# A change to a kernel

A Trainium2 kernel in Tile. Each change is traced through the code before it is run; then its result is given, and at the end why.

## The inputs

From the reference program:

~~~python
kernel_name = 'mk_perceiver_d1_seqx_r2_31ae89'
~~~

The reference program's inputs, by name, type and shape:

~~~text
x: float32 [16, 128, 512]
ctx_1024: float32 [16, 2048, 512]
L0_attn_Wq_down: float32 [512, 1024]
L0_attn_Wk_down: float32 [512, 1024]
L0_attn_Wv_down: float32 [512, 1024]
L0_attn_Wq_up_c: float32 [64, 16]
L0_attn_Wq_up_e: float32 [64, 16]
L0_attn_Wk_up_c: float32 [64, 16]
L0_attn_Wk_up_e: float32 [64, 16]
L0_attn_Wv_up: float32 [64, 32]
L0_attn_Wc: float32 [512, 512]
L0_ffn_Wr: float32 [8, 512]
L0_ffn_A: float32 [8, 64, 512]
L0_ffn_Bw: float32 [8, 512, 64]
~~~

## The kernel

This version passes the check below.

~~~python
import math
from contextlib import ExitStack
import numpy as np
import concourse.bass as bass
import concourse.tile as tile
from concourse import bacc, mybir
from concourse._compat import with_exitstack
from concourse.bass_utils import run_bass_kernel_spmd
F32 = mybir.dt.float32
F32R = mybir.dt.float32r
AF = mybir.ActivationFunctionType
ALU = mybir.AluOpType
AX = mybir.AxisListType
PSUM = bass.MemoryType.PSUM
DRAM = bass.MemoryType.DRAM
P = 128
B, S, V, D = 16, 128, 2048, 512
H, L, DH = 16, 64, 32
DE = DH // 2
E, R = 8, 64
KC = D // P
VC = V // 512
HC = H // 4
GB = 4
EPS = 1e-5
SCALE = 1.0 / math.sqrt(DH)
NEG = -1e30
C_ID, C_MASK, C_COS, C_SIN, C_RANK = 0, 128, 256, 272, 288
C_N = 296
POOL_T = (3, 7)
POOL_N = (3, 7)
AHEAD = 2
def constants():
    c = np.zeros((P, C_N), np.float32)
    c[:, C_ID : C_ID + P] = np.eye(P)
    c[:, C_MASK : C_MASK + P] = np.where(np.tril(np.ones((S, S), bool)), 0.0, NEG)
    inv = (1.0 / np.float32(10000.0) ** (np.arange(0, DE, 2, dtype=np.float32) / DE)).astype(np.float32)
    freqs = np.arange(S, dtype=np.float32)[:, None] * inv[None, :]
    emb = np.concatenate((freqs, freqs), axis=-1)
    c[:, C_COS : C_COS + DE] = np.cos(emb)
    c[:, C_SIN : C_SIN + DE] = np.sin(emb) * np.tile(np.array([-1.0, 1.0], np.float32), DE // 2)
    c[:, C_RANK : C_RANK + E] = np.arange(E, 0, -1)
    return c
class Split:
    def __init__(self, hi, lo):
        self.hi, self.lo = hi, lo
    def __getitem__(self, at):
        return Split(self.hi[at], self.lo[at])
    def flat(self, pattern):
        return Split(self.hi.rearrange(pattern), self.lo.rearrange(pattern))
@with_exitstack
def perceiver_block(ctx: ExitStack, tc: tile.TileContext, io: dict, out: bass.AP):
    nc = tc.nc
    const = ctx.enter_context(tc.tile_pool(name="const", bufs=1))
    sb = ctx.enter_context(tc.tile_pool(name="sb", bufs=1))
    ps = ctx.enter_context(tc.tile_pool(name="ps", bufs=1, space=PSUM))
    dram = ctx.enter_context(tc.tile_pool(name="dram", bufs=1, space=DRAM))
    BUFS = {
        "stage": 4, "ctx_hi": 5, "ctx_lo": 5, "sc": 2,
        "pT_hi": 2, "pT_lo": 2, "x": 2, "h": 1, "h1": 1, "hT_hi": 1, "hT_lo": 1, "hT1_hi": 1, "hT1_lo": 1, "x1": 3, "f2k": 2, "vv": 2,
        "qk": 1, "qT_hi": 1, "qT_lo": 1, "att": 3, "aT": 2,
    }
    def new(tag, shape, name, dt=F32):
        return sb.tile(shape, dt, tag=tag, name=name, bufs=BUFS.get(tag, 2))
    PBUFS = {
        "sc": 2, "trB": 1, "av": 1, "tr": 2, "acc": 2}
    def bank(tag, name):
        return ps.tile([P, 512], F32, tag=tag, name=name, bufs=PBUFS[tag])
    def new_split(tag, shape, name):
        return Split(
            new(f"{tag}_hi", shape, f"{name}_hi", F32R), new(f"{tag}_lo", shape, f"{name}_lo", F32R)
        )
    def split(dst, src, low=None):
        nc.scalar.copy(dst.hi, src)
        (low or nc.vector).tensor_tensor(dst.lo, src, dst.hi.bitcast(F32), ALU.subtract)
    def product(acc, a, b, start, stop):
        nc.tensor.matmul(acc, a.hi, b.hi, start=start, stop=False)
        nc.tensor.matmul(acc, a.hi, b.lo, start=False, stop=False)
        nc.tensor.matmul(acc, a.lo, b.hi, start=False, stop=stop)
    cst = const.tile([P, C_N], F32, name="cst")
    nc.sync.dma_start(cst, io["consts"])
    ident = cst[:, C_ID : C_ID + P]
    mask = cst[:, C_MASK : C_MASK + S]
    mhalf = const.tile([P, 1], F32, name="mhalf")
    nc.gpsimd.memset(mhalf, -0.5)
    kb = Split(
        const.tile([P, HC, 4, S], F32R, name="kb_hi"), const.tile([P, HC, 4, S], F32R, name="kb_lo")
    )
    nc.gpsimd.memset(kb.hi.bitcast(F32), 0.0)
    nc.gpsimd.memset(kb.lo.bitcast(F32), 0.0)
    spill = dram.tile([B, S, D], F32, name="spill")
    rest_of = dram.tile([B, S, D], F32, name="rest_of")
    w_r = const.tile([P, KC, E], F32, name="w_r")
    nc.gpsimd.dma_start(w_r, io["WrT"].rearrange("(c p) n -> p c n", p=P))
    def small(n, tag, name, parts=P):
        return new(tag, [parts, n], name)
    def layernorm(src, name, tag="h"):
        stats = small(6, "stats", f"st_{name}")
        nc.vector.bn_stats(stats, src)
        mv = small(2, "mv", f"mv_{name}")
        nc.vector.bn_aggr(mv, stats)
        rstd = small(1, "rstd", f"rs_{name}")
        nc.gpsimd.tensor_scalar_add(rstd, mv[:, 1:2], EPS)
        nc.gpsimd.tensor_tensor(rstd, rstd, mhalf, ALU.pow)
        h = new(tag, [P, D], f"h_{name}")
        nc.vector.tensor_scalar(h, src, mv[:, 0:1], rstd, ALU.subtract, ALU.mult)
        return h
    def turned(src, name, at=0, tag="tr"):
        tr = bank(tag, f"tr_{name}")
        for c in range(4):
            nc.tensor.transpose(
                tr[:, c * P : (c + 1) * P], src[:, at + c * P : at + (c + 1) * P], ident
            )
        return tr
    def blocks(tr):
        return tr.rearrange("p (c t) -> p c t", c=4)
    w = {}
    def load_weights():
        for n in "qkvc":
            w[n] = Split(
                const.tile([P, KC, D], F32R, name=f"w_{n}_hi", tag=f"w_{n}_hi", bufs=1),
                const.tile([P, KC, D], F32R, name=f"w_{n}_lo", tag=f"w_{n}_lo", bufs=1),
            ) if n != "c" else None
        ups = {}
        for n in "qkv":
            up = ups[n] = const.tile([P, 2 * DH], F32, name=f"up_{n}")
            nc.gpsimd.memset(up, 0.0)
            for j in range(2):
                rows, at = slice(j * L, (j + 1) * L), j * DH
                if n == "v":
                    nc.gpsimd.dma_start(up[rows, at : at + DH], io["Wv_up"])
                else:
                    nc.gpsimd.dma_start(up[rows, at : at + DE], io[f"W{n}_up_c"])
                    nc.gpsimd.dma_start(up[rows, at + DE : at + DH], io[f"W{n}_up_e"])
        for n in "qkv":
            down = []
            for g, part in enumerate(("hi", "lo")):
                t = const.tile([P, 4, D], F32, tag=f"w_c_{part}", name=f"down_{n}_{g}", bufs=1)
                nc.sync.dma_start(
                    t, io[f"W{n}_downT"][g * 512 : (g + 1) * 512].rearrange("(a p) c -> p a c", p=P)
                )
                down.append(t)
            yield
            for c in range(KC):
                fold = bank("acc", f"fold_{n}_{c}")
                for pair in range(H // 2):
                    nc.tensor.matmul(
                        fold[:, pair * 2 * DH : (pair + 1) * 2 * DH],
                        down[pair // 4][:, pair % 4, c * P : (c + 1) * P],
                        ups[n],
                        start=True,
                        stop=True,
                    )
                split(w[n][:, c, :], fold)
                yield
        w["c"] = Split(
            const.tile([P, KC, D], F32R, name="w_c_hi", tag="w_c_hi", bufs=1),
            const.tile([P, KC, D], F32R, name="w_c_lo", tag="w_c_lo", bufs=1),
        )
        for i in range(2):
            t = new("stage", [P, 2, D], f"wc_{i}")
            nc.sync.dma_start(t, io["Wc"].rearrange("(c p) n -> p c n", p=P)[:, 2 * i : 2 * i + 2])
            split(w["c"][:, 2 * i : 2 * i + 2, :], t)
        yield
    class Stream:
        def __init__(self, tag, source, pool_parts):
            self.tag, self.source, self.pool_parts = tag, source, pool_parts
            self.ready, self.n = {}, 0
        def get(self, k):
            while self.n < min(k + 1 + AHEAD, 2 * VC * B):
                i = self.n
                t = new("stage", [P, 2, 512], f"{self.tag}_st_{i}")
                nc.sync.dma_start(t, self.source(*divmod(i, 2 * VC)))
                s = new_split("ctx", [P, 2, 512], f"{self.tag}_{i}")
                split(s, t, nc.gpsimd if i % (2 * VC) in self.pool_parts else None)
                self.ready[i] = s
                self.n += 1
            return self.ready.pop(k)
    def source_T(b, i):
        v, half = divmod(i, 2)
        return io["ctxT"][b, half * 256 : (half + 1) * 256, v * 512 : (v + 1) * 512].rearrange(
            "(c p) n -> p c n", p=P
        )
    def source_N(b, i):
        return io["ctx"][b, i * 256 : (i + 1) * 256].rearrange("(j p) d -> p j d", p=P)
    stream_T = Stream("ctxT", source_T, POOL_T)
    stream_N = Stream("ctx", source_N, POOL_N)
    state, tokens, heads = {}, {}, {}
    def scores(b):
        x = new("x", [P, D], f"x_{b}")
        nc.sync.dma_start(x, io["x"][b])
        h = layernorm(x, f"1_{b}", "h1")
        yield
        hT = new_split("hT1", [P, KC, S], f"hT1_{b}")
        split(hT, blocks(turned(h, f"1_{b}", 0, "trB")))
        yield
        sc = []
        mx = small(VC, "mx", f"mx_{b}")
        for v in range(VC):
            acc = bank("sc", f"psc_{b}_{v}")
            if v % 2 == 0:
                sc.append(new("sc", [P, 1024], f"sc_{b}_{v}"))
            for half in range(2):
                ct = stream_T.get((b * VC + v) * 2 + half)
                for j in range(2):
                    c = 2 * half + j
                    product(acc, hT[:, c, :], ct[:, j, :], c == 0, c == KC - 1)
                if half == 1:
                    nc.vector.tensor_scalar(
                        sc[-1][:, v % 2 * 512 : (v % 2 + 1) * 512], acc, 1.0, None, ALU.mult, ALU.max,
                        accum_out=mx[:, v : v + 1],
                    )
                yield
        nm = small(1, "nm", f"nm_{b}")
        nc.vector.tensor_reduce(nm, mx, AX.X, ALU.max, negate=True)
        parts = small(2, "parts", f"parts_{b}")
        for i in range(2):
            nc.scalar.activation(sc[i], sc[i], AF.Exp, bias=nm, accum_out=parts[:, i : i + 1])
        den = small(1, "den", f"den_{b}")
        nc.gpsimd.tensor_tensor(den, parts[:, :1], parts[:, 1:], ALU.add)
        rden = small(1, "rden", f"rden_{b}")
        nc.vector.reciprocal(rden, den)
        state[b] = (sc, rden)
        yield
    def gather(b):
        sc, rden = state.pop(b)
        def turn(v):
            pT = new_split("pT", [P, 4, P], f"pT_{b}_{v}")
            split(pT, blocks(turned(sc[v // 2], f"p_{b}_{v}", v % 2 * 512, "trB")))
            return pT
        acc = bank("av", f"av_{b}")
        ahead = turn(0)
        yield
        for v in range(VC):
            now = ahead
            if v == VC - 1:
                x = new("x", [P, D], f"xx_{b}")
                nc.sync.dma_start(x, io["x"][b])
            for half in range(2):
                ct = stream_N.get((b * VC + v) * 2 + half)
                for j in range(2):
                    n = 2 * half + j
                    product(
                        acc, now[:, n, :], ct[:, j, :],
                        v == 0 and n == 0, v == VC - 1 and n == 3,
                    )
                if half == 0 and v + 1 < VC:
                    ahead = turn(v + 1)
                yield
        x1 = new("x1", [P, D], f"x1_{b}")
        nc.vector.scalar_tensor_tensor(x1, acc, rden, x, ALU.mult, ALU.add)
        tokens[b] = x1
        yield
    def project(b):
        x1 = tokens.pop(b)
        h = layernorm(x1, f"2_{b}")
        hT = new_split("hT", [P, KC, S], f"hT2_{b}")
        yield
        split(hT, blocks(turned(h, f"2_{b}")))
        yield
        qk = new("qk", [P, 2, D], f"qk_{b}")
        vv = new("vv", [P, D], f"vv_{b}")
        for i, n in enumerate("qkv"):
            acc = bank("acc", f"{n}_{b}")
            for c in range(KC):
                product(acc, hT[:, c, :], w[n][:, c, :], c == 0, c == KC - 1)
                if c == 1:
                    yield
            nc.scalar.copy(vv if n == "v" else qk[:, i, :], acc)
            if n == "k":
                e = qk.rearrange("p i (h f) -> p (i h) f", f=DH)[:, :, DE:]
                rot = new("f2k", [P, 2 * H, DE], f"rot_{b}")
                for odd in range(2):
                    nc.gpsimd.tensor_tensor(
                        rot[:, :, odd::2],
                        e[:, :, 1 - odd :: 2],
                        cst[:, None, C_SIN + odd : C_SIN + DE : 2].to_broadcast([P, 2 * H, DE // 2]),
                        ALU.mult,
                    )
                nc.vector.tensor_tensor(
                    e, e, cst[:, None, C_COS : C_COS + DE].to_broadcast([P, 2 * H, DE]), ALU.mult
                )
                nc.vector.tensor_tensor(e, e, rot, ALU.add)
            yield
        qT = new_split("qT", [P, HC, S], f"qT_{b}")
        split(qT, blocks(turned(qk[:, 0, :], f"q_{b}")))
        kT = blocks(turned(qk[:, 1, :], f"k_{b}"))
        for j in range(4):
            rows = slice(j * DH, (j + 1) * DH)
            split(kb[rows, :, j, :], kT[rows])
        heads[b] = (x1, qT, vv)
        yield
    def attend(b):
        x1, qT, vv = heads.pop(b)
        nmx = small(H, "nmx", f"nmx_{b}")
        sm = small(H, "sm", f"sm_{b}")
        rsm = small(H, "rsm", f"rsm_{b}")
        atts = []
        for c in range(HC):
            acc = bank("acc", f"pss_{b}_{c}")
            product(acc, qT[:, c, :], kb[:, c].flat("p h t -> p (h t)"), True, True)
            att = new("att", [P, 4, S], f"att_{b}_{c}")
            hs = slice(4 * c, 4 * c + 4)
            for i in range(4):
                nc.vector.tensor_tensor_reduce(
                    att[:, i, :], acc[:, i * S : (i + 1) * S], mask, 1.0, -3e38, ALU.add, ALU.max,
                    accum_out=nmx[:, 4 * c + i : 4 * c + i + 1],
                )
            nc.vector.tensor_scalar_mul(nmx[:, hs], nmx[:, hs], -SCALE)
            for i in range(4):
                at = 4 * c + i
                nc.scalar.activation(
                    att[:, i, :], att[:, i, :], AF.Exp,
                    bias=nmx[:, at : at + 1], scale=SCALE, accum_out=sm[:, at : at + 1],
                )
            nc.vector.reciprocal(rsm[:, hs], sm[:, hs])
            nc.gpsimd.tensor_tensor(
                att, att, rsm[:, hs, None].to_broadcast([P, 4, S]), ALU.mult
            )
            atts.append(att)
            yield
        acc = bank("acc", f"y_{b}")
        for c in range(HC):
            aT = new("aT", [P, 4, S], f"aT_{b}_{c}")
            nc.scalar.copy(
                aT, blocks(turned(atts[c].rearrange("p h t -> p (h t)"), f"a_{b}_{c}"))
            )
            for j in range(4):
                at = c * P + j * DH
                nc.tensor.matmul(
                    acc[j * DH : (j + 1) * DH, c * P : (c + 1) * P],
                    vv[:, at : at + DH], aT[:, j, :], start=True, stop=True,
                )
            yield
        yT = new_split("hT", [P, HC, S], f"yT_{b}")
        split(yT, blocks(acc))
        acc = bank("acc", f"o_{b}")
        yield
        for c in range(HC):
            product(acc, yT[:, c, :], w["c"][:, c, :], c == 0, c == HC - 1)
        x2 = new("f2k", [P, D], f"x2_{b}")
        nc.vector.tensor_tensor(x2, acc, x1, ALU.add)
        nc.gpsimd.dma_start(spill[b], x2)
        yield
    def load_experts():
        for n, key in (("a", "AT"), ("b", "BT")):
            w[n] = []
            for i in range(2):
                t = new("stage", [P, 2, D], f"w{n}_{i}")
                nc.sync.dma_start(t, io[key].rearrange("(c p) n -> p c n", p=P)[:, 2 * i : 2 * i + 2])
                s = new_split("ctx", [P, 2, D], f"w_{n}_{i}")
                split(s, t)
                w[n].append(s)
        yield
    def prepare(b0):
        shape = [P, KC, GB, S]
        n = "kq"[b0 // GB % 2]
        hT = Split(
            const.tile(shape, F32R, tag=f"w_{n}_hi", name=f"hT3_hi_{b0}", bufs=1),
            const.tile(shape, F32R, tag=f"w_{n}_lo", name=f"hT3_lo_{b0}", bufs=1),
        )
        first = small(KC * GB, "first", f"first_{b0}")
        for g in range(GB):
            x2 = new("x", [P, D], f"x3_{b0}_{g}")
            nc.sync.dma_start(x2, spill[b0 + g])
            h = layernorm(x2, f"3_{b0}_{g}", "h1")
            r = new("hT1_hi", [P, D], f"res_{b0}_{g}")
            nc.gpsimd.tensor_tensor(r, x2, h, ALU.add)
            nc.sync.dma_start(rest_of[b0 + g], r)
            split(hT[:, :, g, :], blocks(turned(h, f"3_{b0}_{g}", 0, "trB")))
            yield
        first = first.rearrange("p (c g) -> p c g", c=KC)
        nc.gpsimd.tensor_tensor(
            first, hT.hi[:, :, :, 0].bitcast(F32), hT.lo[:, :, :, 0].bitcast(F32), ALU.add
        )
        lg = bank("av", f"lg_{b0}")
        for c in range(KC):
            nc.tensor.matmul(
                lg[:GB, :E], first[:, c, :], w_r[:, c, :], start=(c == 0), stop=(c == KC - 1)
            )
        def tiny(n, tag):
            return sb.tile([GB, n], F32, tag=f"g_{tag}", name=f"g_{tag}_{b0}", bufs=1)
        rank = cst[:GB, C_RANK : C_RANK + E]
        z = tiny(E, "z")
        nc.vector.tensor_copy(z, lg[:GB, :E])
        top, best = [], []
        for n in range(2):
            m, key, k, one = tiny(1, f"m{n}"), tiny(E, f"key{n}"), tiny(1, f"k{n}"), tiny(E, f"one{n}")
            nc.vector.tensor_reduce(m, z, AX.X, ALU.max)
            nc.vector.scalar_tensor_tensor(key, z, m, rank, ALU.is_equal, ALU.mult)
            nc.vector.tensor_reduce(k, key, AX.X, ALU.max)
            nc.vector.tensor_scalar(one, rank, k, None, ALU.is_equal)
            top.append(m)
            best.append(one)
            if n == 0:
                rest = tiny(E, "rest")
                nc.vector.scalar_tensor_tensor(rest, one, -3e38, z, ALU.mult, ALU.add)
                z = rest
        nm, ex, dn = tiny(1, "nm"), tiny(1, "ex"), tiny(1, "dn")
        nc.vector.tensor_scalar_mul(nm, top[0], -1.0)
        nc.scalar.activation(ex, top[1], AF.Exp, bias=nm)
        nc.vector.tensor_scalar_add(dn, ex, 1.0)
        nc.vector.reciprocal(dn, dn)
        gate = tiny(E, "gate")
        nc.vector.scalar_tensor_tensor(gate, best[1], ex, best[0], ALU.mult, ALU.add)
        wide = new("hT1_lo", [GB, E, R], f"wide_{b0}")
        nc.vector.tensor_scalar(wide, gate[:, :, None].to_broadcast([GB, E, R]), dn, None, ALU.mult)
        yield
        gp = bank("av", f"gp_{b0}")
        for m in range(KC):
            nc.tensor.matmul(
                gp[:, m * GB : (m + 1) * GB],
                wide.rearrange("b e r -> b (e r)")[:, m * P : (m + 1) * P],
                ident[:GB, :GB],
                start=True,
                stop=True,
            )
        gT = small(KC * GB, "gT", f"gT_{b0}")
        nc.vector.tensor_copy(gT, gp[:, : KC * GB])
        group[b0] = (hT, gT)
        yield
    def experts(b0):
        hT, gT = group.pop(b0)
        mid = []
        for m in range(KC):
            if m % 2 == 0:
                pair = Split(
                    new("stage", [P, 2, GB, S], f"mid_hi_{b0}_{m}", F32R),
                    new("stage", [P, 2, GB, S], f"mid_lo_{b0}_{m}", F32R),
                )
            acc = bank("sc", f"mid_{b0}_{m}")
            for c in range(KC):
                product(
                    acc,
                    w["a"][c // 2][:, c % 2, m * P : (m + 1) * P],
                    hT[:, c].flat("p g t -> p (g t)"),
                    c == 0,
                    c == KC - 1,
                )
            gated = new("pT_lo", [P, GB, S], f"gated_{b0}_{m}")
            nc.vector.tensor_tensor(
                gated,
                acc.rearrange("p (g t) -> p g t", g=GB),
                gT[:, m * GB : (m + 1) * GB, None].to_broadcast([P, GB, S]),
                ALU.mult,
            )
            split(pair[:, m % 2], gated)
            mid.append(pair[:, m % 2])
            yield
        for g in range(GB):
            acc = bank("sc", f"ffn_{b0}_{g}")
            for m in range(KC):
                product(acc, mid[m][:, g, :], w["b"][m // 2][:, m % 2, :], m == 0, m == KC - 1)
            res = new("pT_hi", [P, D], f"back_{b0}_{g}")
            nc.sync.dma_start(res, rest_of[b0 + g])
            o = new("vv", [P, D], f"out_{b0}_{g}")
            nc.vector.tensor_tensor(o, acc, res, ALU.add)
            nc.gpsimd.dma_start(out[b0 + g], o)
            yield
    def run(jobs):
        steps = []
        for n, (g, count, start, end) in enumerate(jobs):
            steps += [(start + (k + 0.5) / count * (end - start), n, g) for k in range(count)]
            steps.append((end, n, g))
        for _, _, g in sorted(steps, key=lambda s: s[:2]):
            next(g, None)
        for g, *_ in jobs:
            for _ in g:
                raise AssertionError("a job has more steps than it said")
    group = {}
    folding = load_weights()
    jobs = [(folding, 16, 0.0, 1.6)]
    for b in range(B):
        jobs += [
            (scores(b), 11, b - 0.25, b + 1.0),
            (gather(b), 10, b + 1.1, b + 2.15),
            (project(b), 9, b + 2.25, b + 3.0),
            (attend(b), 10, b + 3.1, b + 4.0),
        ]
    t = B + 1.2
    jobs.append((load_experts(), 1, t, t))
    for n in range(B // GB):
        jobs.append((prepare(n * GB), 7, t, t + 0.4))
        t = max(t + 0.4, B + 1.5)
        jobs.append((experts(n * GB), 9, t, t + 0.5))
        t += 0.1 if n + 2 < B // GB else 1.0
    run(jobs)
def kernel(**inputs):
    def laid(a):
        return np.ascontiguousarray(a)
    p = {k.removeprefix("L0_attn_").removeprefix("L0_ffn_"): np.asarray(v) for k, v in inputs.items()}
    arrays = {
        "x": laid(p["x"]),
        "ctx": laid(p["ctx_1024"]),
        "ctxT": laid(p["ctx_1024"].transpose(0, 2, 1)),
        "Wq_downT": laid(p["Wq_down"].T),
        "Wk_downT": laid(p["Wk_down"].T),
        "Wv_downT": laid(p["Wv_down"].T),
        "Wq_up_c": laid(p["Wq_up_c"]),
        "Wq_up_e": laid(p["Wq_up_e"]),
        "Wk_up_c": laid(p["Wk_up_c"]),
        "Wk_up_e": laid(p["Wk_up_e"]),
        "Wv_up": laid(p["Wv_up"]),
        "Wc": laid(p["Wc"]),
        "WrT": laid(p["Wr"].T),
        "AT": laid(p["A"].reshape(E * R, D).T),
        "BT": laid(p["Bw"].transpose(0, 2, 1).reshape(E * R, D)),
        "consts": constants(),
    }
    nc = bacc.Bacc("TRN2", target_bir_lowering=False, num_devices=1)
    io = {
        n: nc.dram_tensor(f"in_{n}_dram", a.shape, F32, kind="ExternalInput").ap()
        for n, a in arrays.items()
    }
    out = nc.dram_tensor("out_0_dram", (B, S, D), F32, kind="ExternalOutput").ap()
    with tile.TileContext(nc, schedule_with_timeline_sim=True) as tc:
        perceiver_block(tc, io, out)
    r = run_bass_kernel_spmd(nc, [{f"in_{n}_dram": a for n, a in arrays.items()}], core_ids=[0])
    return r.results[0]["out_0_dram"]
~~~

## The check

Each version is built for the chip and then run in the instruction-level simulator with its race detector on. The run must end, and the outputs must be finite and agree with the reference within bounds. A version can fail by a data race, a semaphore race, a deadlock, NaN or inf, wrong values, a read of memory that it has not written, or a refusal by the build. The simulator fills memory that was never written with NaN and refuses most reads of bytes that still belong to an earlier tile. Tile gives a tile its slot at its first write; tiles of one tag take their slots in the order in which the code first writes them, while other ready work may be reordered; a deadlock over slots is found when the kernel is built. The race detector takes semaphore waits and drains, with what follows from them, as order. Queue order serves between TensorE's matmuls and transposes, except in the row-tile case below; on another engine it does not order a compute instruction's write after an earlier compute instruction's read, whatever the distance. It also counts as data races, when nothing orders them, two engines on one PSUM bank and 32-partition quadrant, reads included; two matmuls from different row tiles of one tiling mode into one bank and quadrant; and two Pool instructions in which different Q7 cores both read or both write the same 16 partitions, the cores being counted from each operand's start partition. A wait on an engine's compute instruction covers its earlier compute instructions. Most reads of SBUF or PSUM bytes last written under another tensor's name are refused, padding included.

## Change 1, to the kernel above

~~~diff
--- before.py
+++ after.py
@@ -86,12 +86,9 @@
     kb = Split(
         const.tile([P, HC, 4, S], F32R, name="kb_hi"), const.tile([P, HC, 4, S], F32R, name="kb_lo")
     )
-    nc.gpsimd.memset(kb.hi.bitcast(F32), 0.0)
-    nc.gpsimd.memset(kb.lo.bitcast(F32), 0.0)
     spill = dram.tile([B, S, D], F32, name="spill")
     rest_of = dram.tile([B, S, D], F32, name="rest_of")
     w_r = const.tile([P, KC, E], F32, name="w_r")
-    nc.gpsimd.dma_start(w_r, io["WrT"].rearrange("(c p) n -> p c n", p=P))
     def small(n, tag, name, parts=P):
         return new(tag, [parts, n], name)
     def layernorm(src, name, tag="h"):
@@ -116,6 +113,8 @@
         return tr.rearrange("p (c t) -> p c t", c=4)
     w = {}
     def load_weights():
+        nc.gpsimd.memset(kb.hi.bitcast(F32), 0.0)
+        nc.gpsimd.memset(kb.lo.bitcast(F32), 0.0)
         for n in "qkvc":
             w[n] = Split(
                 const.tile([P, KC, D], F32R, name=f"w_{n}_hi", tag=f"w_{n}_hi", bufs=1),
@@ -128,10 +127,10 @@
             for j in range(2):
                 rows, at = slice(j * L, (j + 1) * L), j * DH
                 if n == "v":
-                    nc.gpsimd.dma_start(up[rows, at : at + DH], io["Wv_up"])
+                    nc.sync.dma_start(up[rows, at : at + DH], io["Wv_up"])
                 else:
-                    nc.gpsimd.dma_start(up[rows, at : at + DE], io[f"W{n}_up_c"])
-                    nc.gpsimd.dma_start(up[rows, at + DE : at + DH], io[f"W{n}_up_e"])
+                    nc.sync.dma_start(up[rows, at : at + DE], io[f"W{n}_up_c"])
+                    nc.sync.dma_start(up[rows, at + DE : at + DH], io[f"W{n}_up_e"])
         for n in "qkv":
             down = []
             for g, part in enumerate(("hi", "lo")):
@@ -343,6 +342,7 @@
         nc.gpsimd.dma_start(spill[b], x2)
         yield
     def load_experts():
+        nc.sync.dma_start(w_r, io["WrT"].rearrange("(c p) n -> p c n", p=P))
         for n, key in (("a", "AT"), ("b", "BT")):
             w[n] = []
             for i in range(2):
@@ -353,12 +353,18 @@
                 w[n].append(s)
         yield
     def prepare(b0):
-        shape = [P, KC, GB, S]
-        n = "kq"[b0 // GB % 2]
-        hT = Split(
-            const.tile(shape, F32R, tag=f"w_{n}_hi", name=f"hT3_hi_{b0}", bufs=1),
-            const.tile(shape, F32R, tag=f"w_{n}_lo", name=f"hT3_lo_{b0}", bufs=1),
-        )
+        shape = [P, 2, GB, S]
+        hT = []
+        for i in range(2):
+            if b0 // GB % 2:
+                hi, lo = (
+                    const.tile(shape, F32R, tag=f"w_{'qk'[i]}_{n}", name=f"hT3_{n}_{b0}_{i}", bufs=1)
+                    for n in ("hi", "lo")
+                )
+            else:
+                hi = new("sc", shape, f"hT3_hi_{b0}_{i}", F32R)
+                lo = new(("sc", "ctx_lo")[i], shape, f"hT3_lo_{b0}_{i}", F32R)
+            hT.append(Split(hi, lo))
         first = small(KC * GB, "first", f"first_{b0}")
         for g in range(GB):
             x2 = new("x", [P, D], f"x3_{b0}_{g}")
@@ -367,12 +373,18 @@
             r = new("hT1_hi", [P, D], f"res_{b0}_{g}")
             nc.gpsimd.tensor_tensor(r, x2, h, ALU.add)
             nc.sync.dma_start(rest_of[b0 + g], r)
-            split(hT[:, :, g, :], blocks(turned(h, f"3_{b0}_{g}", 0, "trB")))
+            tr = blocks(turned(h, f"3_{b0}_{g}", 0, "trB"))
+            for i in range(2):
+                split(hT[i][:, :, g, :], tr[:, 2 * i : 2 * i + 2])
             yield
         first = first.rearrange("p (c g) -> p c g", c=KC)
-        nc.gpsimd.tensor_tensor(
-            first, hT.hi[:, :, :, 0].bitcast(F32), hT.lo[:, :, :, 0].bitcast(F32), ALU.add
-        )
+        for i in range(2):
+            nc.gpsimd.tensor_tensor(
+                first[:, 2 * i : 2 * i + 2],
+                hT[i].hi[:, :, :, 0].bitcast(F32),
+                hT[i].lo[:, :, :, 0].bitcast(F32),
+                ALU.add,
+            )
         lg = bank("av", f"lg_{b0}")
         for c in range(KC):
             nc.tensor.matmul(
@@ -433,7 +445,7 @@
                 product(
                     acc,
                     w["a"][c // 2][:, c % 2, m * P : (m + 1) * P],
-                    hT[:, c].flat("p g t -> p (g t)"),
+                    hT[c // 2][:, c % 2].flat("p g t -> p (g t)"),
                     c == 0,
                     c == KC - 1,
                 )
@@ -469,21 +481,26 @@
                 raise AssertionError("a job has more steps than it said")
     group = {}
     folding = load_weights()
-    jobs = [(folding, 16, 0.0, 1.6)]
+    jobs = [(folding, 16, -0.1, 0.9)]
+    first = [
+        ((-0.6, 0.5), (0.5, 1.1), (1.1, 1.6), (1.6, 2.2)),
+        ((0.6, 1.5), (1.5, 2.2), (2.25, 2.9), (2.9, 3.6)),
+        ((1.4, 2.4), (2.5, 3.4), (3.5, 4.2), (4.25, 5.0)),
+    ]
     for b in range(B):
-        jobs += [
-            (scores(b), 11, b - 0.25, b + 1.0),
-            (gather(b), 10, b + 1.1, b + 2.15),
-            (project(b), 9, b + 2.25, b + 3.0),
-            (attend(b), 10, b + 3.1, b + 4.0),
-        ]
-    t = B + 1.2
-    jobs.append((load_experts(), 1, t, t))
-    for n in range(B // GB):
-        jobs.append((prepare(n * GB), 7, t, t + 0.4))
-        t = max(t + 0.4, B + 1.5)
-        jobs.append((experts(n * GB), 9, t, t + 0.5))
-        t += 0.1 if n + 2 < B // GB else 1.0
+        o = b - 0.6
+        times = ((o - 0.25, o + 1.0), (o + 1.1, o + 2.15), (o + 2.25, o + 3.0), (o + 3.1, o + 4.0))
+        if b < len(first):
+            times = first[b]
+        for job, count, when in zip((scores, gather, project, attend), (11, 10, 9, 10), times):
+            jobs.append((job(b), count, *when))
+    t = B - 0.6
+    jobs.append((load_experts(), 1, t + 0.9, t + 0.9))
+    for n, (p0, p1, e0, e1) in enumerate(
+        ((0.95, 1.2, 1.2, 1.7), (1.3, 1.7, 1.7, 2.3), (1.8, 2.3, 2.3, 2.9), (3.05, 3.3, 3.3, 3.9))
+    ):
+        jobs.append((prepare(n * GB), 7, t + p0, t + p1))
+        jobs.append((experts(n * GB), 9, t + e0, t + e1))
     run(jobs)
 def kernel(**inputs):
     def laid(a):
~~~

### Trace

1. The hunks in order.
 - The two `kb` memsets move from the top into `load_weights`, still on GpSimd. The `w_r` load leaves the top.
 - The `up` loads move from the GpSimd queue to the SP queue.
 - `load_experts` now loads `w_r` on SP.
 - `prepare` replaces one `hT` pair, `[P, KC, GB, S]` in tags `w_k_*`/`w_q_*`, by two pairs of `[P, 2, GB, S]`. Even groups use SBUF tags `sc` and `ctx_lo`; odd groups use `w_q_*` and `w_k_*`.
 - The split of the transposed bank becomes two half splits, and the `first` add becomes two Pool adds.
 - `experts` indexes `hT[c // 2][:, c % 2]`.
 - The job times are rewritten. `BUFS`, `PBUFS` and the expert arithmetic have no hunk.

2. `kb`: are the zeros traced before the diagonal blocks? The first `next(folding)` is at -0.1 + 0.5/16 = -0.069. `split(kb[rows, :, j, :], kT[rows])` of batch 0 comes in its project, 1.1 to 1.6. The memsets precede it in code order, so Tile orders the writes. Closed.

3. `up`: `nc.gpsimd.memset(up, 0.0)` is followed by DMAs into the same tile, now from SP. No dtype cast or accumulate is involved, so SP may carry them; the Trainium skill's DMA page ties only cast and accumulate to GpSimd. The cross-engine order comes from Tile's tile history. The tile is written whole by the memset before the fold matmuls read it.

4. `w_r`: its load is traced at t + 0.9 with t = 15.4, so 16.3. The first read, in the `lg` matmuls, is in `prepare(0)`, which starts at 16.35. Written under its own name before the read.

5. Fold against batch 0: `load_weights` runs from -0.1 to 0.9, and project(0) starts at 1.1. All 16 steps (3 times 1 + 4, plus 1) are traced by 0.9, so `w["q"]`, `w["k"]`, `w["v"]` are written before use, and `w["c"]` before attend(0) at 1.6.

6. `load_experts` at 16.3 keeps four `ctx_hi` and four `ctx_lo` tiles alive out of 5. Does gather(15) still need new ones? It runs from 15.5 to 16.55, with step k at 15.5 + 0.105(k + 0.5). Step 6 (16.18) calls `get(125)`, which with `AHEAD = 2` allocates through 127, the last. So no stream tile is first written after the expert tiles. Tile 127 is read at step 8 (16.39) and then frees its slot. The fifth `ctx_lo` slot is then available to `hT3_lo_0_1`.

7. `hT` for group 0, n = 0, so `b0 // GB % 2` is 0 and the else branch runs.
 - i = 0: `hi = new("sc", ...)`, and `("sc", "ctx_lo")[0]` gives `lo` in `sc` as well.
 - i = 1: `hi = new("sc", ...)`, and `lo` in `ctx_lo`.
 That is three tiles of tag `sc`: hi_0, lo_0, hi_1. Each is 2 * 4 * 128 * 4 = 4096 bytes, the size of a scores tile `[P, 1024]` F32, so size is no obstacle.

8. How many slots has `sc`? `BUFS` says `"sc": 2`, and `new` passes `bufs=BUFS.get(tag, 2)`. The `"sc": 2` in `PBUFS` belongs to the PSUM pool and gives nothing here. So three tiles share two slots.

9. Can one of the first two be released before hi_1 is written? First writes at g = 0, by `split(hT[i][:, :, g, :], ...)`: i = 0 writes hi_0 (`nc.scalar.copy`) and lo_0 (`tensor_tensor`), which take both slots once batch 15's scores tiles are free. Those are last read by `turn(3)`, traced at gather step 5 (16.08), so the two slots do come free. Then i = 1 writes hi_1 and needs a slot.
 Remaining accessors of hi_0 and lo_0:
 - the writes at g = 1, 2, 3;
 - the Pool add `hT[0].hi[:, :, :, 0]` with `hT[0].lo`;
 - in `experts(0)`, the products for c = 0 and 1 at every m from 0 to 3.
 A tile's release depends on all its accessors.

10. Do those accessors need hi_1? The router: `lg` accumulates c = 0..3 over `first`, whose columns 2:4 are computed from `hT[1].hi`. The gate, `gT` and `gated` follow from it. In experts, m = 0 accumulates c = 0..3 in one bank, and c = 2 reads `hT[1].hi`. `bank("sc", ...)` in PSUM has two slots, so m = 2 needs the m = 0 bank evacuated by the `gated` multiply, which follows the c = 2 and c = 3 products and `gT`. The m = 3 products of c = 0 and 1 similarly need m = 1 finished. These are the last reads of both hi_0 and lo_0.

11. The cycle: hi_1's first write waits for the release of hi_0 or lo_0; that release waits for the m = 2 and m = 3 reads; those wait for the banks of m = 0 and 1; those wait for products with hi_1. Reordering ready work cannot break it, since every edge is a data or slot dependence. Group 2 has the same three tiles.

12. Group 1: `prepare(4)` starts at 16.7 while project(15) runs 16.65 to 17.4 and still reads `w["q"]` and `w["k"]`. The hT3 tiles in `w_q_*` and `w_k_*` would wait for those reads, which use other tags (`h`, `hT`, `tr`, `acc`). That looks like a delay and adds no certain fault.

13. Remaining places: `hT[c // 2][:, c % 2]` gives chunk c for c = 0..3, matching `tr[:, 2 * i : 2 * i + 2]`. The Pool adds touch SBUF only, and their two halves of `first` are disjoint. `lg` in tag `av` is traced at step 4, 16.35 + 4.5/7 * 0.25 = 16.51, after gather(15)'s last read of its bank at 16.4975. No fault in these.

14. Weighing: the arithmetic and indices hold up, but three simultaneously live tiles in a two-slot tag form a cycle on every schedule, found while the kernel is built. The forecast is a deadlock over the SBUF slots of `sc`, met in `prepare(0)` before anything is simulated.

Verdict before the run: it deadlocks (chance of passing: 3 in 100).

### Result

The version deadlocked.

~~~text
DeadlockException: Deadlock detected!
Tile yT_2_hi_2313 (needed by I-2315, InstTensorCopy from kernel.py::74) is waiting for a slot of tag 'hT_hi' of pool 'sb' (bufs=1); all of that tag's slots are held by hT2_3_hi_2227.
Tile xx_6_3455 (needed by I-3456, InstDMACopy from kernel.py::237) is waiting for a slot of tag 'x' of pool 'sb' (bufs=2); all of that tag's slots are held by x_8_3419, xx_5_2961.
Tile x1_5_3057 (needed by I-3058, InstTensorScalarPtr from kernel.py::250) is waiting for a slot of tag 'x1' of pool 'sb' (bufs=3); all of that tag's slots are held by x1_2_1661, x1_3_2120, x1_4_2563.
Tile av_6_3091 (needed by I-3123, InstMatmult from kernel.py::77) is waiting for a slot of tag 'av' of pool 'ps' (bufs=1); all of that tag's slots are held by av_5_2597.
Tile tr_p_6_3_3346 (needed by I-3347, InstMatmult from kernel.py::108) is waiting for a slot of tag 'trB' of pool 'ps' (bufs=1); all of that tag's slots are held by tr_p_6_2_3249.
Tile pT_6_2_hi_3247 (needed by I-3254, InstTensorCopy from kernel.py::74) is waiting for a slot of tag 'pT_hi' of pool 'sb' (bufs=2); all of that tag's slots are held by pT_6_0_hi_3092, pT_6_1_hi_3129.
Tile sc_7_2_3257 (needed by I-3324, InstTensorScalarPtr from kernel.py::208) is waiting for a slot of tag 'sc' of pool 'sb' (bufs=2); all of that tag's slots are held by sc_6_2_2763, sc_7_0_3044.
Tile ctxT_62_hi_3260 (needed by I-3262, InstTensorCopy from kernel.py::74) is waiting for a slot of tag 'ctx_hi' of pool 'sb' (bufs=5); all of that tag's slots are held by ctx_48_hi_2965, ctx_49_hi_3032, ctx_50_hi_3119, ctx_51_hi_3180, ctx_52_hi_3237.
Tile ctxT_st_64_3377 (needed by I-3378, InstDMACopy from kernel.py::172) is waiting for a slot of tag 'stage' of pool 'sb' (bufs=4); all of that tag's slots are held by ctxT_st_62_3258, ctxT_st_63_3312, ctx_st_53_3289, ctx_st_54_3332.
If the tiles on a line above must be live at the same time, raise bufs= for their tag or give some of them another tag.
[cut]
~~~

## Trying a fix

The printed part ends at [cut]. Its first line has yT_2_hi waiting for the one 'hT_hi' slot, held by hT2_3_hi. Change 1 puts attend(2) at 4.25 to 5.0 and project(3) at 4.65 to 5.4. Thus hT2_3 is written at 4.775, yT_2 at 4.8875, o_2 at 4.9625, k_3 at 5.025 and v_3 at 5.19. Tag 'acc' keeps that order: k_3 follows o_2, o_2 needs yT_2, and yT_2 needs hT2_3 released by the k and v products. The kernel before had v_3 ahead of o_2. A repair must restore that; (4.5, 5.4) gives batch 2 the steady spacing. The later lines likely follow. Hidden behind it, steps 7 to 11 hold: prepare puts three live tiles in two 'sc' slots, so the second hi goes to the spare ctx_hi slot.

~~~diff
--- before.py
+++ after.py
@@ -363,5 +363,5 @@
                 )
             else:
-                hi = new("sc", shape, f"hT3_hi_{b0}_{i}", F32R)
+                hi = new(("sc", "ctx_hi")[i], shape, f"hT3_hi_{b0}_{i}", F32R)
                 lo = new(("sc", "ctx_lo")[i], shape, f"hT3_lo_{b0}_{i}", F32R)
             hT.append(Split(hi, lo))
@@ -486,5 +486,5 @@
         ((-0.6, 0.5), (0.5, 1.1), (1.1, 1.6), (1.6, 2.2)),
         ((0.6, 1.5), (1.5, 2.2), (2.25, 2.9), (2.9, 3.6)),
-        ((1.4, 2.4), (2.5, 3.4), (3.5, 4.2), (4.25, 5.0)),
+        ((1.4, 2.4), (2.5, 3.4), (3.5, 4.2), (4.5, 5.4)),
     ]
     for b in range(B):
~~~

With attend(2) at 4.5 to 5.4, v_3 is first written at 5.19, before o_2 at 5.355, so hT2_3 can drain and free the slot for yT_2. In prepare, sc holds two tiles, and ctx_hi holds four expert tiles plus one, exactly 5, all 4096 bytes. No space is added. The remaining risk is the tail: the exact fit in ctx_hi, and prepare(4) waiting for project(15) to release w_q and w_k. No cycle shows there, so a pass is likely. Chance of passing: 85 in 100.

The patched version passed the check.

The run confirms that both edits together pass; neither was tested alone, and the patched version was not run on a chip. That the later printed lines followed from batch 2, called likely in the try, stays unproven line by line. The patch cures the fault. It gives up the earlier slot of attend(2), which now ends at 5.4 rather than 5.0. The try's sentence that a repair must restore the lead of `v_3` over `o_2` is too strict: a separate tag for `yT` would also break this cycle, though it takes more SBUF.

## Why change 1 failed

Tiles of one tag are first written in the order in which the code writes them: that is the stated rule for Tile, and it decides the case. A tile that waits for a slot holds back the tile that its reader writes, and with it the tiles first written later in that tag: `yT_2` holds back `o_2`, and `o_2` holds back `k_3`.

The passing kernel shared tag `hT` between `project` and `attend` as well. Its spacing protected it: `v` of batch b+1 was first written at b + 3.792, before `o` of batch b at b + 3.955.

The second fault has the simpler rule: tiles that must all be live at once cannot outnumber the slots of their tag. Before the change `prepare` took its `hT` pair from the `w_k` and `w_q` tags and none from `sc`.

On a chip. The build stops while the instructions are being ordered, so no program exists and nothing reaches a chip.

The trace in hindsight. The outcome was forecast rightly, but from another fault than the one reported. Steps 7 to 11 decided it, on three `hT3` tiles in two `sc` slots, while the printed message concerns batches 2 to 8, with `sc` held by `sc_6_2` and `sc_7_0`.

Step 14 is false where it says "met in `prepare(0)`": the build stopped earlier. Step 1 noted "The job times are rewritten", yet no step compared attend(2) with project(3).

The `sc` cycle of steps 9 to 11 follows from the code but was not run alone, and the printed result does not settle it.

To carry over. When a change rewrites job times, compare the jobs that overlap, above all where an irregular table meets the regular spacing. For each tag that two jobs share, whatever its bufs, check that a holder of the slot that is waited for can finish its reads without a tile that stands, in its own tag's first-write order, behind one that needs the waiting tile.
